# Phase 1 attention: Q and K operands padded to the full 64-row half with zeroed rows, the max/ones row moved to the end of the half, and two closing-schedule keys retuned

A Trainium2 kernel in raw Bass, reviewed for correctness before it was run.

## The reference

~~~python
import numpy as np
import jax
import jax.numpy as jnp
def _softmax(x, axis=-1):
    return jax.nn.softmax(x, axis=axis)
def _gelu(x):
    return jax.nn.gelu(x, approximate=True)
def _silu(x):
    return jax.nn.silu(x)
def _sigmoid(x):
    return jax.nn.sigmoid(x)
def _layernorm(x, axis=-1, eps=1e-05):
    m = jnp.mean(x, axis=axis, keepdims=True)
    v = jnp.var(x, axis=axis, keepdims=True)
    return (x - m) / jnp.sqrt(v + eps)
def _scatter_add(tgt, idx, src, axis=0):
    return tgt.at[idx].add(src)
def _segment_sum(src, seg, n):
    return jax.ops.segment_sum(src, seg, n)
kernel_name = 'mk_sandwich_d2_jaxref_r4_c20565'
def setup_inputs(seed: int=0):
    np.random.seed(seed)
    _w = jnp.asarray
    def _L0_attn_setup():
        import jax, jax.numpy as jnp
        import numpy as np
        import math
        B, T, D, H = (4, 512, 256, 16)
        HD = D // H
        ROPE_BASE = 10000.0
        def apply_rope(x):
            t, hd = (x.shape[2], x.shape[3])
            half = hd // 2
            theta = 1.0 / ROPE_BASE ** (jnp.arange(0, hd, 2, dtype=jnp.float32) / hd)
            pos = jnp.arange(1, t + 1, dtype=jnp.float32)
            ang = pos[:, None] * theta[None, :]
            ang = jnp.concatenate([ang, ang], axis=-1)
            sin, cos = (jnp.sin(ang), jnp.cos(ang))
            rot = jnp.concatenate([-x[..., half:], x[..., :half]], axis=-1)
            return x * cos[None, None, :, :] + rot * sin[None, None, :, :]
        key = jax.random.key(seed)
        ks = jax.random.split(key, 9)
        s = 1.0 / math.sqrt(D)
        return {'x': jax.random.normal(ks[0], (B, T, D), dtype=jnp.float32), 'Wq': jax.random.normal(ks[1], (D, D), dtype=jnp.float32) * s, 'bq': jax.random.normal(ks[2], (D,), dtype=jnp.float32) * 0.01, 'Wk': jax.random.normal(ks[3], (D, D), dtype=jnp.float32) * s, 'bk': jax.random.normal(ks[4], (D,), dtype=jnp.float32) * 0.01, 'Wv': jax.random.normal(ks[5], (D, D), dtype=jnp.float32) * s, 'bv': jax.random.normal(ks[6], (D,), dtype=jnp.float32) * 0.01, 'Wo': jax.random.normal(ks[7], (D, D), dtype=jnp.float32) * s, 'bo': jax.random.normal(ks[8], (D,), dtype=jnp.float32) * 0.01}
    _L0_attn_in = _L0_attn_setup()
    def _L0_ffn_setup():
        import jax, jax.numpy as jnp
        import numpy as np
        DIM = 256
        HIDDEN = 768
        SCALE = 1.0 / 127.0
        def _dequant(w_int, dtype):
            return w_int.astype(dtype) * jnp.asarray(SCALE, dtype)
        key = jax.random.key(seed)
        k_x, k_g, k_u, k_d = jax.random.split(key, 4)
        x = jax.random.normal(k_x, (4, 512, DIM), dtype=jnp.float32)
        w_gate = jax.random.randint(k_g, (HIDDEN, DIM), -127, 128, dtype=jnp.int32)
        w_up = jax.random.randint(k_u, (HIDDEN, DIM), -127, 128, dtype=jnp.int32)
        w_down = jax.random.randint(k_d, (DIM, HIDDEN), -127, 128, dtype=jnp.int32)
        return {'x': x, 'w_gate': w_gate, 'w_up': w_up, 'w_down': w_down}
    _L0_ffn_in = _L0_ffn_setup()
    def _L1_attn_setup():
        import jax, jax.numpy as jnp
        import numpy as np
        B, N, D = (2, 512, 256)
        H, DH = (16, 64)
        SOFTCLAMP = 50.0
        SCALE = DH ** (-0.5)
        key = jax.random.key(seed)
        ks = jax.random.split(key, 5)
        std = D ** (-0.5)
        return {'x': jax.random.normal(ks[0], (B, N, D), dtype=jnp.float32), 'Wq': jax.random.normal(ks[1], (H * DH, D), dtype=jnp.float32) * std, 'Wk': jax.random.normal(ks[2], (H * DH, D), dtype=jnp.float32) * std, 'Wv': jax.random.normal(ks[3], (H * DH, D), dtype=jnp.float32) * std, 'Wo': jax.random.normal(ks[4], (D, H * DH), dtype=jnp.float32) * std}
    _L1_attn_in = _L1_attn_setup()
    def _L1_ffn_setup():
        import jax, jax.numpy as jnp
        import numpy as np
        DIM = 256
        def _reference_tuple_inner(x, W_r, W_k, W_v, mu_r, mu_k):
            B, T, C = x.shape
            x_prev = jnp.concatenate([jnp.zeros((B, 1, C), x.dtype), x[:, :-1, :]], axis=1)
            xr = mu_r * x + (1.0 - mu_r) * x_prev
            xk = mu_k * x + (1.0 - mu_k) * x_prev
            r = jax.nn.sigmoid(jnp.einsum('btc,dc->btd', xr, W_r))
            k = jnp.einsum('btc,dc->btd', xk, W_k)
            k_act = jnp.square(jax.nn.relu(k))
            out = r * jnp.einsum('btc,dc->btd', k_act, W_v)
            new_state = x[:, -1, :]
            return (out, new_state)
        key = jax.random.key(seed)
        ks = jax.random.split(key, 6)
        B, T, C = (8, 512, DIM)
        x = jax.random.normal(ks[0], (B, T, C), dtype=jnp.float32)
        s = 1.0 / np.sqrt(C)
        W_r = jax.random.uniform(ks[1], (C, C), jnp.float32, -s, s)
        W_k = jax.random.uniform(ks[2], (C, C), jnp.float32, -s, s)
        W_v = jax.random.uniform(ks[3], (C, C), jnp.float32, -s, s)
        mu_r = jax.random.uniform(ks[4], (C,), jnp.float32)
        mu_k = jax.random.uniform(ks[5], (C,), jnp.float32)
        return {'x': x, 'W_r': W_r, 'W_k': W_k, 'W_v': W_v, 'mu_r': mu_r, 'mu_k': mu_k}
    _L1_ffn_in = _L1_ffn_setup()
    _d = {'L0_attn_x': _L0_attn_in['x'], 'L0_attn_Wq': _L0_attn_in['Wq'], 'L0_attn_bq': _L0_attn_in['bq'], 'L0_attn_Wk': _L0_attn_in['Wk'], 'L0_attn_bk': _L0_attn_in['bk'], 'L0_attn_Wv': _L0_attn_in['Wv'], 'L0_attn_bv': _L0_attn_in['bv'], 'L0_attn_Wo': _L0_attn_in['Wo'], 'L0_attn_bo': _L0_attn_in['bo'], 'L0_ffn_w_gate': _L0_ffn_in['w_gate'], 'L0_ffn_w_up': _L0_ffn_in['w_up'], 'L0_ffn_w_down': _L0_ffn_in['w_down'], 'L1_attn_Wq': _L1_attn_in['Wq'], 'L1_attn_Wk': _L1_attn_in['Wk'], 'L1_attn_Wv': _L1_attn_in['Wv'], 'L1_attn_Wo': _L1_attn_in['Wo'], 'L1_ffn_W_r': _L1_ffn_in['W_r'], 'L1_ffn_W_k': _L1_ffn_in['W_k'], 'L1_ffn_W_v': _L1_ffn_in['W_v'], 'L1_ffn_mu_r': _L1_ffn_in['mu_r'], 'L1_ffn_mu_k': _L1_ffn_in['mu_k']}
    _x0 = _d['L0_attn_x']
    _d['L0_attn_x'] = jax.random.normal(jax.random.fold_in(jax.random.key(seed), 1), (8, 512, 256), dtype=_x0.dtype)
    del _x0
    return _d
def reference(L0_attn_x, L0_attn_Wq, L0_attn_bq, L0_attn_Wk, L0_attn_bk, L0_attn_Wv, L0_attn_bv, L0_attn_Wo, L0_attn_bo, L0_ffn_w_gate, L0_ffn_w_up, L0_ffn_w_down, L1_attn_Wq, L1_attn_Wk, L1_attn_Wv, L1_attn_Wo, L1_ffn_W_r, L1_ffn_W_k, L1_ffn_W_v, L1_ffn_mu_r, L1_ffn_mu_k):
    def _L0_attn_ref(x, Wq, bq, Wk, bk, Wv, bv, Wo, bo):
        import jax, jax.numpy as jnp
        import numpy as np
        import math
        B, T, D, H = (4, 512, 256, 16)
        HD = D // H
        ROPE_BASE = 10000.0
        def apply_rope(x):
            t, hd = (x.shape[2], x.shape[3])
            half = hd // 2
            theta = 1.0 / ROPE_BASE ** (jnp.arange(0, hd, 2, dtype=jnp.float32) / hd)
            pos = jnp.arange(1, t + 1, dtype=jnp.float32)
            ang = pos[:, None] * theta[None, :]
            ang = jnp.concatenate([ang, ang], axis=-1)
            sin, cos = (jnp.sin(ang), jnp.cos(ang))
            rot = jnp.concatenate([-x[..., half:], x[..., :half]], axis=-1)
            return x * cos[None, None, :, :] + rot * sin[None, None, :, :]
        b, t, d = x.shape
        h, hd = (H, HD)
        q = x @ Wq.T + bq
        k = x @ Wk.T + bk
        v = x @ Wv.T + bv
        split = lambda z: z.reshape(b, t, h, hd).transpose(0, 2, 1, 3)
        q, k, v = (split(q), split(k), split(v))
        q = apply_rope(q)
        k = apply_rope(k)
        scale = math.sqrt(hd)
        att = jnp.einsum('bhqd,bhkd->bhqk', q, k) / scale
        mask = jnp.tril(jnp.ones((t, t), dtype=bool))
        att = jnp.where(mask[None, None, :, :], att, -jnp.inf)
        att = jax.nn.softmax(att, axis=-1)
        y = jnp.einsum('bhqk,bhkd->bhqd', att, v)
        y = y.transpose(0, 2, 1, 3).reshape(b, t, d)
        y = y @ Wo.T + bo
        return y
    def _L0_ffn_ref(x, w_gate, w_up, w_down):
        import jax, jax.numpy as jnp
        import numpy as np
        DIM = 256
        HIDDEN = 768
        SCALE = 1.0 / 127.0
        def _dequant(w_int, dtype):
            return w_int.astype(dtype) * jnp.asarray(SCALE, dtype)
        wg = _dequant(w_gate, x.dtype)
        wu = _dequant(w_up, x.dtype)
        wd = _dequant(w_down, x.dtype)
        gate = jnp.einsum('bsd,hd->bsh', x, wg)
        up = jnp.einsum('bsd,hd->bsh', x, wu)
        h = jax.nn.silu(gate) * up
        return jnp.einsum('bsh,dh->bsd', h, wd)
    def _L1_attn_ref(x, Wq, Wk, Wv, Wo):
        import jax, jax.numpy as jnp
        import numpy as np
        B, N, D = (2, 512, 256)
        H, DH = (16, 64)
        SOFTCLAMP = 50.0
        SCALE = DH ** (-0.5)
        b, n, _ = x.shape
        q = jnp.einsum('bnd,fd->bnf', x, Wq).reshape(b, n, H, DH).transpose(0, 2, 1, 3)
        k = jnp.einsum('bnd,fd->bnf', x, Wk).reshape(b, n, H, DH).transpose(0, 2, 1, 3)
        v = jnp.einsum('bnd,fd->bnf', x, Wv).reshape(b, n, H, DH).transpose(0, 2, 1, 3)
        sim = jnp.einsum('bhid,bhjd->bhij', q, k) * SCALE
        sim = SOFTCLAMP * jnp.tanh(sim / SOFTCLAMP)
        causal = jnp.tril(jnp.ones((n, n), dtype=bool))
        sim = jnp.where(causal, sim, jnp.finfo(sim.dtype).min)
        attn = jax.nn.softmax(sim, axis=-1)
        out = jnp.einsum('bhij,bhjd->bhid', attn, v)
        out = out.transpose(0, 2, 1, 3).reshape(b, n, H * DH)
        return jnp.einsum('bnf,df->bnd', out, Wo)
    def _L1_ffn_ref(x, W_r, W_k, W_v, mu_r, mu_k):
        import jax, jax.numpy as jnp
        import numpy as np
        DIM = 256
        def _reference_tuple_inner(x, W_r, W_k, W_v, mu_r, mu_k):
            B, T, C = x.shape
            x_prev = jnp.concatenate([jnp.zeros((B, 1, C), x.dtype), x[:, :-1, :]], axis=1)
            xr = mu_r * x + (1.0 - mu_r) * x_prev
            xk = mu_k * x + (1.0 - mu_k) * x_prev
            r = jax.nn.sigmoid(jnp.einsum('btc,dc->btd', xr, W_r))
            k = jnp.einsum('btc,dc->btd', xk, W_k)
            k_act = jnp.square(jax.nn.relu(k))
            out = r * jnp.einsum('btc,dc->btd', k_act, W_v)
            new_state = x[:, -1, :]
            return (out, new_state)
        return _reference_tuple_inner(x, W_r, W_k, W_v, mu_r, mu_k)[0]
    x = L0_attn_x
    x = x + _layernorm(_L0_attn_ref(_layernorm(x, axis=-1), L0_attn_Wq, L0_attn_bq, L0_attn_Wk, L0_attn_bk, L0_attn_Wv, L0_attn_bv, L0_attn_Wo, L0_attn_bo), axis=-1)
    x = x + _layernorm(_L0_ffn_ref(_layernorm(x, axis=-1), L0_ffn_w_gate, L0_ffn_w_up, L0_ffn_w_down), axis=-1)
    x = x + _layernorm(_L1_attn_ref(_layernorm(x, axis=-1), L1_attn_Wq, L1_attn_Wk, L1_attn_Wv, L1_attn_Wo), axis=-1)
    x = x + _layernorm(_L1_ffn_ref(_layernorm(x, axis=-1), L1_ffn_W_r, L1_ffn_W_k, L1_ffn_W_v, L1_ffn_mu_r, L1_ffn_mu_k), axis=-1)
    return x
_drawn_inputs = setup_inputs
def setup_inputs(seed=0):
    import zlib
    import numpy as np
    out = dict(_drawn_inputs(seed))
    spreads = {}
    factors = {'L0_attn_bq': 6.671, 'L0_attn_bk': 8.0}
    for name, (base, spread) in spreads.items():
        noise = np.random.default_rng([zlib.crc32(name.encode()), seed]).standard_normal(out[name].shape)
        drawn = base * np.exp(spread * noise) if base else spread * noise
        out[name] = jnp.asarray(drawn.astype(out[name].dtype))
    for name, factor in factors.items():
        out[name] = (out[name] * factor).astype(out[name].dtype)
    return out
~~~

## The kernel before

This version passed the check below.

Parts that the change does not touch are left out, as marked.

~~~python
import math
import numpy as np
import concourse.bass as bass
from concourse import mybir
from contextlib import ExitStack
from dataclasses import dataclass
F32 = mybir.dt.float32
F32R = mybir.dt.float32r
I32 = mybir.dt.int32
BF16 = mybir.dt.bfloat16
ALU = mybir.AluOpType
ACT = mybir.ActivationFunctionType
BATCH, T, D = 8, 512, 256
P = 128
NT = T // P
NC = D // P
EPS = 1e-5
BANK = 512
H0, HD0 = 16, 16
ROW0 = 64
KMAX = 3 * HD0
HID = 768
NM = HID // P
WSCALE = 1.0 / 127.0
H1, HD1 = 16, 64
F1 = H1 * HD1
NP1 = H1 // 2
CLAMP = 50.0
UNITS1 = ((0,), (3, 1), (2,))
OFF1 = (0, 640, 1024, 512)
ROWS1 = 1280
PAIRS = 8
PSLOTS = 3
SLOT = (0, 1, 2, 1, 0, 1, 2, 1)
UNITS = 5
MASKED = -1.0e30
# ... lines 37 to 41 left out
class Schedule:
# ... lines 43 to 51 left out
    def iteration(self, j, pieces):
        for piece in self.order:
            if piece[0] in pieces and (not isinstance(j, int) or self.present(j, piece)):
                pieces[piece[0]](j - self.shift[piece], *piece[1:])
    def loop(self):
# ... lines 57 to 60 left out
class Units:
# ... lines 62 to 93 left out
    def last_user(self, b, use):
        j, n = self.iteration(b, use), self.index[use] - len(self.units)
        while not isinstance(j, int) or j + n // len(self.order) >= self.schedule.first:
            last, it = self.order[n % len(self.order)], j + n // len(self.order)
            if not isinstance(it, int) or self.present(it, last):
                return n, it, last
            n -= len(self.units)
# ... lines 101 to 122 left out
PAIR_UNITS = ((0,), (3, 1), (2,))
MAX_UNITS = (((3, 0),), ((2, 0), (0, 3 * P)), ((1, 0),))
OFF0 = (0, 640, 1024, 512)
ROWS0 = 1280
SLOTS = 24
ROPES = 4
HALF0 = HD0 // 2
SPAN = 2 * P
FRONT = 2 * NC + NC
PLACED = 16 * 3 * 2
START_HEATS = 16
ROUND_HEATS = 3
END_HEATS = 9
VSTEP = HD0 + 1
VROW = H0 * VSTEP + 16
VONES = 256
DIRECT = NP1 - 2
HALVES = (slice(0, NT // 2), slice(NT // 2, NT))
def last_batch(i):
    return isinstance(i, int) and i == BATCH - 1
def split_terms(hi, lo, whi, wlo):
    return ((hi, whi), (lo, whi), (hi, wlo))
# ... lines 145 to 151 left out
def program(nc, a):
    x_mid = nc.dram_tensor("x_mid", (BATCH, T, D), F32, kind="Internal").ap()
    tok = lambda ap, i: ap[i].rearrange("(t p) d -> p t d", p=P)
    with ExitStack() as ctx:
        psum = ctx.enter_context(nc.psum_tensor("psum", [P, 8, BANK], F32))
        banks = [psum[:, b, :] for b in range(8)]
        ident = ctx.enter_context(nc.sbuf_tensor("ident", [P, P], F32))
        expo = ctx.enter_context(nc.sbuf_tensor("expo", [P, NT], F32))
        pool_holder = ctx.enter_context(nc.sbuf_tensor("l1_pool_holder", [P, NP1], F32))
# ... lines 161 to 185 left out
class Raw:
# ... lines 187 to 202 left out
    def split(self, pe, i, count):
        if isinstance(i, int) and i == 0:
            pe.wait_ge(self.low_done, count)
class Norm:
# ... lines 207 to 217 left out
    def statistics(self, dve, i, n, src, eps, half=None):
        nc = self.nc
        tiles = slice(0, NT) if half is None else HALVES[half]
        for t in range(tiles.start, tiles.stop):
            nc.vector.bn_stats(self.stats[:, t, :], src(t)).then_inc(self.stats_ready.sem, 1)
# ... lines 223 to 229 left out
    def gpsimd(self, pool, i, n, half=None):
        tiles = slice(0, NT) if half is None else HALVES[half]
        pool.wait_ge(self.var_ready.sem, self.var_ready.at(i, n + 1 + (half or 0)))
        self.nc.gpsimd.tensor_tensor(self.rstd[:, tiles], self.veps[:, tiles], self.expo[:, tiles],
# ... lines 234 to 251 left out
def phase1(nc, block, ctx, memory, a, x_mid, tok, banks, psum, ident, expo):
    def sb(name, shape, dt=F32):
        return memory.enter_context(nc.sbuf_tensor("l0_" + name, shape, dt))
    def sbr(name, shape, dt=F32):
        return memory.enter_context(nc.sbuf_tensor("l0_" + name, shape, dt, side="right"))
    def sem(name):
        return ctx.enter_context(nc.semaphore("l0_" + name))
# ... lines 259 to 268 left out
    sin = sb("sin", [P, T])
    qT = sb("qT", [P, PAIRS, T], F32R)
    kT = sb("kT", [P, PAIRS, T], F32R)
    probs = sb("probs", [P, PSLOTS, 2, ROWS0])
    v0 = sb("v0", [P, NT, VROW])
# ... lines 274 to 282 left out
    rows_of = sb("rows_of", [P, 2, P], BF16)
    rowmax = sb("rowmax", [P, NT, PAIRS // 2, 2, 2])
    rden = sb("rden", [P, NT, 4])
    pool_holder = sb("pool_holder", [P, PAIRS])
    norm_x = Norm(nc, sb, sig, expo, "x", 1)
    wgu = [sbr("wgu" + s, [P, NC, 2 * HID], F32R) for s in ("_hi", "_lo")]
# ... lines 289 to 295 left out
    with nc.sbuf_tensor("l0_staging", [P, 2 * NM, T], F32, side="right") as raw:
# ... lines 297 to 301 left out
    table = {
# ... lines 303 to 330 left out
        "att_T_hi": {(0,): 32.97, (1,): 33.27},
        "att_T_lo": {(0,): 32.43, (1,): 32.69},
        "o": {(0,): 34.97, (1,): 35.99},
        "o_out": {(0,): 33.18, (1,): 35.19},
# ... lines 335 to 354 left out
        "x2_rstd": {(): 56.52},
        "x2_norm": {(): 55.83},
        "x2": {(): 57.55},
        "store": {(): 66.71},
    }
    times = {(name, *which): time for name, entries in table.items() for which, time in entries.items()}
    schedule = Schedule(times, SLOTS)
    lo, hi = schedule.loop()
    loading_table = {
        "load": {(6,): 0, (7,): 0, (8,): 1.07, (9,): 1.69, (10,): 7.44, (11,): 9.65, (12,): 10.57, (13,): 12.7, (14,): 14.47, (15,): 14.65, (16,): 22.59, (17,): 22.88},
        "fetch": {(14,): 0, (15,): 0, (16,): 4.15, (17,): 4.79},
        "loaded": {(): 23.9},
        "warm": {(0,): 0, (1,): 0, (2,): 2.52, (3,): 6.3, (4,): 7.51, (5,): 10.86, (6,): 11.07, (7,): 11.82, (8,): 12.28, (9,): 13.75, (10,): 15.31, (11,): 16.34, (12,): 16.45, (13,): 16.97, (14,): 22.19, (15,): 23.9},
    }
    loading = {(name, *which): time for name, entries in loading_table.items() for which, time in entries.items()}
    def program(eng, pieces):
        for j in range(schedule.first, BATCH):
            if j == lo:
                with eng.Fori(lo, hi + 1) as i:
                    schedule.iteration(i, pieces)
            elif not lo < j <= hi:
                schedule.iteration(j, pieces) if j else start(pieces)
        tail_pieces[eng.engine] = pieces
    def start(pieces):
        timed = sorted([*times.items(), *loading.items()], key=lambda entry: round(entry[1] % SLOTS, 3))
        for piece, _ in timed:
            if piece[0] in pieces and (piece in loading or schedule.present(0, piece)):
                pieces[piece[0]](*(() if piece in loading else (-schedule.shift[piece],)), *piece[1:])
    tail_pieces = {}
# ... lines 384 to 401 left out
    rope_split = sig("rope_split", ROPES)
    placed = [sig("placed_" + which, ROPES // 2 * PLACED) for which in ("k", "q")]
    max_placed = sig("max_placed", 32 * 4)
    masked = sig("masked", 3 * PAIRS)
    rden_ready = sig("rden_ready", 4)
    o_normed = sig("o_normed", NT)
    x2_normed = sig("x2_normed", NT // 2)
    th_ready = sig("th_ready", NM)
    hid_hi = sig("hid_hi", NM)
    hid_split = sig("hid_split", NM)
    c_loaded = sem("c_loaded")
    consts = sem("consts")
    ones_placed = sem("ones_placed")
    plan = []
    for c in range(NC):
        for g in range(2):
            cols = slice(g * 2 * SPAN, (g + 1) * 2 * SPAN)
            plan.append((a["wqk"][c * P:(c + 1) * P, cols], wqk[0][:, c, cols], wqk[1][:, c, cols], False))
    for c in range(NC):
        plan.append((a["wv0"][c * P:(c + 1) * P, :], wv0[0][:, c, :], wv0[1][:, c, :], False))
    for c in range(NC):
        plan.append((a["wo"][c * P:(c + 1) * P, :], wo[0][:, c, :], wo[1][:, c, :], False))
    for c in range(NC):
        for g in range(2):
            cols = slice(g * HID, (g + 1) * HID)
            plan.append((a["wgu"][c * P:(c + 1) * P, cols], wgu[0][:, c, cols], wgu[1][:, c, cols], True))
    for m in range(NM):
        plan.append((a["wd"][m * P:(m + 1) * P, :], wd[0][:, m, :], wd[1][:, m, :], True))
    weights = Weights(nc, sem, plan, staging)
    def started(i):
        return not isinstance(i, int) or i > 0
    @block.sync
    def _(sp):
        sp.dma_start(xin[:], tok(a["x"], 0)).then_inc(x_loaded.sem, 16)
        for n in range(weights.slots):
            weights.load(sp, n)
        sp.wait_ge(consts, 6)
        for which in (0, 1):
            for half in range(2):
                row = ROW0 * which + KMAX
                sp.dma_start(kT[row:row + 1, 4 * half:4 * half + 4, 0:VONES].bitcast(F32),
                             v0[0:1, :, 0:VONES]).then_inc(ones_placed, 16)
                sp.dma_start(kT[row:row + 1, 4 * half:4 * half + 4, VONES:T].bitcast(F32),
                             v0[0:1, :, 0:T - VONES]).then_inc(ones_placed, 16)
        for n in range(weights.slots, weights.slots + FRONT):
            weights.load(sp, n)
        def place(i, u):
            split = rope_split.at(i, u + 1)
            split = split if isinstance(split, int) else sp.to_reg(split)
            if u % 2 == 0 and started(i):
                scored = (i - 1, "score", 4 * (u // 2) + 3, len(PAIR_UNITS) - 1, 1)
                ring_s.filled(sp, *scored)
            sp.wait_ge(rope_split.sem, split)
            hi, lo = roped
            dst, parts = ((kT, (hi, hi, lo)), (qT, (hi, lo, hi)))[u % 2]
            for k, part in enumerate(parts):
                for e in range(2):
                    row = ROW0 * e + k * HD0
                    sp.dma_start(dst[row:row + HD0, 4 * (u // 2):4 * (u // 2) + 4, :].bitcast(F32),
                                 part[ROW0 * e:ROW0 * e + ROW0, u % 2, :].bitcast(F32)).then_inc(placed[u % 2].sem, 16)
        def maxima(i, g):
            ring_s.freed(sp, i, "maxT", g)
            for e in range(2):
                row = ROW0 * e + KMAX
                sp.dma_start(qT[row:row + 1, 2 * g:2 * g + 2, :].bitcast(F32),
                             maxT[2 * e:2 * e + 2, :].bitcast(F32)).then_inc(max_placed.sem, 16)
        def load_x(i):
            if started(i):
                ring_d.filled(sp, i - 1, "x_T", NT // 2 - 1)
                sp.dma_start(xin[:], tok(a["x"], i)).then_inc(x_loaded.sem, 16)
        def store(i):
            sp.wait_ge(x2_ready.sem, x2_ready.at(i, 1))
            sp.dma_start(tok(x_mid, i), x1[:]).then_inc(x_stored.sem, 16)
        def residual(i):
            if started(i):
                sp.wait_ge(x_stored.sem, x_stored.at(i, 0))
            sp.dma_start(x1[:], tok(a["x"], i)).then_inc(res_loaded.sem, 16)
        program(sp, {"fetch": lambda n: weights.load(sp, n), "place": place, "maxima": maxima, "load_x": load_x, "store": store,
                     "residual": residual})
    @block.gpsimd
    def _(pool):
# ... lines 483 to 490 left out
        for h in range(2):
            eye = rows_of[:, h, ROW0 * h:ROW0 * h + ROW0]
            nc.gpsimd.affine_select(out=eye, in_=eye, compare_op=ALU.not_equal, fill=1.0, base=0,
                                    pattern=[[-1, ROW0]], channel_multiplier=1).then_inc(consts, 1)
        nc.gpsimd.affine_select(out=later[:], in_=later[:], compare_op=ALU.is_ge, fill=MASKED, base=-ROW0,
                                pattern=[[-1, P]], channel_multiplier=1).then_inc(consts, 1)
        pool.wait_ge(consts, 9)
        for h in range(2):
            eye = rows_of[:, h, ROW0 * h:ROW0 * h + ROW0]
            nc.gpsimd.affine_select(out=eye, in_=eye, compare_op=ALU.not_equal, fill=1.0, base=-ROW0,
                                    pattern=[[-1, ROW0]], channel_multiplier=1).then_inc(consts, 1)
        nc.gpsimd.memset(later[0:ROW0, :], 0.0).then_inc(consts, 1)
        pool.wait_ge(consts, 12)
        nc.gpsimd.affine_select(out=later[:], in_=later[:], compare_op=ALU.is_ge, fill=MASKED, base=0,
                                pattern=[[-1, P]], channel_multiplier=1).then_inc(consts, 1)
        nc.gpsimd.memset(pool_holder[:, 0:1], 0.0).then_inc(x2_ready.sem, 1)
        def rope_sum(i, u):
            ring_d.freed(pool, i, "rope", u)
            if u >= 2 or started(i):
                pool.wait_ge(placed[u % 2].sem, placed[u % 2].at(i, PLACED * (u // 2)))
            nc.gpsimd.tensor_tensor(roped[1][:, u % 2, :].bitcast(F32), straight[:], turned[:], ALU.add).then_inc(rope_ready.sem, 1)
        def rope_low(i, u):
            pool.wait_ge(rope_high.sem, rope_high.at(i, u + 1))
            nc.gpsimd.tensor_tensor(roped[1][:, u % 2, :], roped[1][:, u % 2, :].bitcast(F32), roped[0][:, u % 2, :].bitcast(F32),
                                    ALU.subtract).then_inc(rope_split.sem, 1)
        def mask(i, p):
            ring_s.freed(pool, i, "score", p, len(PAIR_UNITS) - 1, 1)
            hold(nc, pool_holder[:, p:p + 1], expo)
            flat = probs[:, SLOT[p], :, :].rearrange("p e c -> p (e c)")
            mask_heads(nc, flat.rearrange("p (n q) -> p n q", q=OFF0[1])[:, :, 0:P], masked)
            for kt in (3, 2):
                mask_heads(nc, probs[:, SLOT[p], :, OFF0[kt]:OFF0[kt] + P], masked)
        def hidden_low(i, m):
            pool.wait_ge(hid_hi.sem, hid_hi.at(i, m + 1))
            nc.gpsimd.tensor_tensor(hT[1][:, m, :], hid[:, m % 2, :], hT[0][:, m, :].bitcast(F32),
                                    ALU.subtract).then_inc(hid_split.sem, 1)
        def x2(i):
            pool.wait_ge(x2_normed.sem, x2_normed.at(i, NT // 2))
            ring_e.freed(pool, i, "down", 2)
            nc.gpsimd.tensor_tensor(x1[:], x1[:], x2n, ALU.add).then_inc(x2_ready.sem, 1)
        program(pool, {
            "x_rstd": lambda i: norm_x.gpsimd(pool, i, 0), "rope_sum": rope_sum, "rope_lo": rope_low, "mask": mask,
            "o_rstd": lambda i: norm_o.gpsimd(pool, i, 0), "x1_rstd": lambda i: norm_1.gpsimd(pool, i, 0),
            "hidden_lo": hidden_low, "x2_rstd": lambda i: norm_2.gpsimd(pool, i, 0), "x2": x2})
    @block.scalar
    def _(act):
        act.dma_start(b_v[:], a["b_v"]).then_inc(c_loaded, 16)
        act.dma_start(b_rope[:], a["b_rope"]).then_inc(c_loaded, 16)
        act.dma_start(b_o[:], a["b_o"].partition_broadcast(P)).then_inc(c_loaded, 16)
        act.dma_start(cos[:], a["cos"]).then_inc(c_loaded, 16)
        act.dma_start(sin[:], a["sin"]).then_inc(c_loaded, 16)
        for n in range(FRONT):
            weights.high(act, n)
# ... lines 544 to 560 left out
        def exponential(i, p, u):
            if u == 0 and p % 2 and (p >= 3 or started(i)):
                ring_d.filled(act, i if p >= 3 else i - 1, "pv", (p - 3) // 2 % 4)
            c0, c1 = u * BANK, min((u + 1) * BANK, ROWS0)
# ... lines 565 to 580 left out
        def gate(i, m):
# ... lines 582 to 584 left out
            nc.scalar.activation(gated[:, m % 2, :], ring_e.unit("gate", m), ACT.Tanh,
                                 scale=0.5 * WSCALE).then_inc(th_ready.sem, 1)
        program(act, {"load": lambda n: weights.high(act, n), "x_T_hi": x_T, "rope_hi": rope_high_part, "v_out": v,
                      "maxT_out": row_max, "exp": exponential,
                      "att_T_hi": y_T("att_T"), "x1_T_hi": y_T("x1_T"), "tanh": gate, "hidden_hi": hidden_high})
    @block.vector
    def _(dve):
        def x_stats(i):
            dve.wait_ge(x_loaded.sem, x_loaded.at(i, 16))
            norm_x.statistics(dve, i, 0, lambda t: xin[:, t, :], EPS)
        def x_norm(i):
            dve.wait_ge(norm_x.rstd_ready.sem, norm_x.rstd_ready.at(i, 1))
            for t in range(NT):
                norm_x.apply(xin[:, t, :], xin[:, t, :], t).then_inc(xn_ready.sem, 1)
        x_stats(0)
        weights.low(dve, 0)
        x_norm(0)
        for n in range(1, FRONT):
            weights.low(dve, n)
        dve.wait_ge(c_loaded, 80)
        dve.wait_ge(consts, 8)
        def later_batch(piece):
            return lambda i: piece(i) if started(i) else None
        def x_T(i, b):
            dve.wait_ge(xT_hi.sem, xT_hi.at(i, b + 1))
            cols = slice(2 * b * P, 2 * (b + 1) * P)
            ring_d.free(nc.vector.tensor_tensor(xT[1][:, :, cols], ring_d.unit("x_T", b)[:, :, 0:2 * P],
                                                   xT[0][:, :, cols].bitcast(F32), ALU.subtract), "x_T", b)
# ... lines 613 to 683 left out
        def x2_norm(i):
            dve.wait_ge(norm_2.rstd_ready.sem, norm_2.rstd_ready.at(i, 1))
            for t in range(NT):
# ... lines 687 to 689 left out
                else:
                    normed.then_inc(x2_normed.sem, 1)
        program(dve, {
            "load": lambda n: weights.low(dve, n), "x_stats": later_batch(x_stats), "x_norm": later_batch(x_norm), "x_T_lo": x_T, "roped": rope, "rmax": row_max,
            "pv_out": pv, "outT_norm": out_T, "att_T_lo": y_T("att_T"), "x1_T_lo": y_T("x1_T"), "o_out": o, "o_stats": o_stats,
            "o_norm": o_norm, "x1_stats": x1_stats, "x1_norm": x1_norm, "gated": gate, "hidden": hidden,
            "x2_stats": x2_stats, "x2_norm": x2_norm})
    @block.tensor
    def _(pe):
# ... lines 699 to 706 left out
        def rope(i, u):
            if u == 0:
                ring_d.freed(pe, i, "x_T", NT // 2 - 1)
            if not started(i):
                pe.wait_ge(weights.low_done, FRONT)
            ring_d.claim(pe, i, "rope", u)
# ... lines 713 to 717 left out
        def v(i, b):
            ring_s.claim(pe, i, "v", b)
            for t in (2 * b, 2 * b + 1):
                last = token_major(nc, ring_s.unit("v", b)[:, (t % 2) * D:(t % 2 + 1) * D], xT, wv0, t, slice(0, D), NC)
            ring_s.fill(last, "v", b)
        def row_max(i, a, k):
            if a % 4 == 0 and k == 0:
                for which in placed:
                    pe.wait_ge(which.sem, which.at(i, PLACED * (a // 4 + 1)))
            ring_d.claim(pe, i, "max", a, k)
            unit = ring_d.unit("max", a, k)
            for t, c0 in MAX_UNITS[k]:
                for e in range(2):
                    rows = slice(ROW0 * e, ROW0 * e + KMAX)
                    nc.tensor.matmul(unit[:, e, c0:c0 + (t + 1) * P], qT[rows, a, t * P:(t + 1) * P],
                                     kT[rows, a, 0:(t + 1) * P], start=(c0 == 0), stop=False)
            for t, c0 in MAX_UNITS[k]:
                for h in range(2):
                    for e in range(2):
                        rows = slice(ROW0 * e, ROW0 * e + ROW0)
                        c1 = c0 + t * P
                        last = nc.tensor.matmul(unit[:, e, c1 + ROW0 * h:c1 + P], rows_of[rows, h, :], later[rows, 0:P - ROW0 * h],
                                                start=False, stop=(t == MAX_UNITS[k][-1][0] and h == 1))
            ring_d.fill(last, "max", a, k)
        def max_T(i, g):
            ring_s.claim(pe, i, "maxT", g)
            ring_d.freed(pe, i, "max", 2 * g + 1, len(MAX_UNITS) - 1)
            for t in range(NT):
                last = nc.tensor.transpose(ring_s.unit("maxT", g)[0:4, t * P:(t + 1) * P],
                                           rowmax[:, t, g, :, :].rearrange("p e a -> p (e a)"), ident[:])
            ring_s.fill(last, "maxT", g)
        def score(i, p, u):
            if p == 0 and u == 0 and isinstance(i, int) and i == 0:
                pe.wait_ge(ones_placed, 128)
            if u == 0:
                pe.wait_ge(max_placed.sem, max_placed.at(i, 32 * (p // 2 + 1)))
            ring_s.claim(pe, i, "score", p, u, 0, also=[("score", p, u, 1)])
            for kt in PAIR_UNITS[u]:
                c0 = OFF0[kt] - u * BANK
                for e in range(2):
                    rows = slice(ROW0 * e, ROW0 * e + KMAX + 1)
                    last = nc.tensor.matmul(ring_s.unit("score", p, u, e)[:, c0:c0 + T - kt * P], kT[rows, p, kt * P:(kt + 1) * P],
                                            qT[rows, p, kt * P:T], start=True, stop=True)
                    if kt == PAIR_UNITS[u][-1]:
                        ring_s.fill(last, "score", p, u, e)
        def pv(i, g):
            ring_d.claim(pe, i, "pv", g)
            pe.wait_ge(masked.sem, masked.at(i, 3 * (2 * g + 2)))
            if g == 0:
                ring_s.freed(pe, i, "v", 1)
            for kt in range(NT):
                for j in range(4):
                    h, p = 4 * g + j, 2 * g + j // 2
# ... lines 771 to 791 left out
        def o(i, b):
            ring_e.claim(pe, i, "o", b)
            ring_e.freed(pe, i, "att_T", NC - 1)
            for t in (2 * b, 2 * b + 1):
                last = token_major(nc, ring_e.unit("o", b)[:, (t % 2) * D:(t % 2 + 1) * D], yT, wo, t, slice(0, D), NC)
            ring_e.fill(last, "o", b)
        def warm(n):
# ... lines 799 to 802 left out
        def hidden_half(name, k):
            def products(i, m):
                ring_e.claim(pe, i, name, m)
                if name == "gate" and m == 0:
                    ring_e.freed(pe, i, "x1_T", NC - 1)
                cols = slice(k * HID + m * P, k * HID + (m + 1) * P)
                ring_e.fill(width_major(nc, ring_e.unit(name, m), yT, wgu, cols, NC), name, m)
            return products
        def down(i, t):
            if t == 0:
                pe.wait_ge(hid_split.sem, hid_split.at(i, NM))
            if t % 2 == 0:
                ring_e.claim(pe, i, "down", t)
            last = token_major(nc, ring_e.unit("down", t // 2 * 2)[:, (t % 2) * D:(t % 2 + 1) * D], hT, wd, t, slice(0, D), NM)
            if t % 2:
                ring_e.fill(last, "down", t - 1)
        program(pe, {"warm": warm, "heat": warm_round, "loaded": lambda: pe.wait_ge(weights.low_done, len(plan)), "x_T": x_T, "rope": rope, "v": v,
                     "max": row_max, "maxT": max_T, "score": score, "pv": pv,
                     "outT": out_T, "att_T": y_T("att_T", att), "x1_T": y_T("x1_T", yn), "o": o, "gate": hidden_half("gate", 0),
                     "up": hidden_half("up", 1), "down": down})
    def placed_all(eng):
        for which in placed:
            eng.wait_ge(which.sem, which.at(BATCH, 0))
    end = BATCH - 1
    ended = Ended(
        roped=lambda eng: ring_d.filled(eng, end, "rope", ROPES - 1),
        projected=lambda eng: ring_s.filled(eng, end, "v", 1),
        placed=placed_all,
        scored=lambda eng: ring_s.filled(eng, end, "score", PAIRS - 1, len(PAIR_UNITS) - 1, 1),
        weighted=lambda eng: ring_d.filled(eng, end, "pv", 3),
        attended=lambda eng: ring_d.freed(eng, end, "outT", 3),
        score_freed=lambda eng: ring_s.freed(eng, end, "score", PAIRS - 1, len(PAIR_UNITS) - 1, 1),
        x1_ready=lambda eng: eng.wait_ge(x1_ready.sem, x1_ready.at(BATCH, 0)),
        up_done=lambda eng: ring_e.filled(eng, end, "up", NM - 1),
# ... lines 837 to 840 left out
def phase2(nc, block, ctx, memory, a, x_mid, tok, banks, psum, ident, expo, pool_holder, tail):
    def sb(name, shape, dt=F32):
        return memory.enter_context(nc.sbuf_tensor("l1_" + name, shape, dt))
    def sbr(name, shape, dt=F32):
        return memory.enter_context(nc.sbuf_tensor("l1_" + name, shape, dt, side="right"))
    def sem(name):
        return ctx.enter_context(nc.semaphore("l1_" + name))
    def sig(name, per):
        return Signal(sem(name), per)
    def split_weight(name, shape, side):
        place = memory.enter_context
        hi = place(nc.sbuf_tensor(f"l1_{name}_hi", shape, F32R, side=side))
        with nc.sbuf_tensor(f"l1_{name}_raw", shape, F32, side=side) as raw:
            pass
        return hi, place(nc.sbuf_tensor(f"l1_{name}_lo", shape, F32R, side=side)), raw
# ... lines 856 to 876 left out
    with ExitStack() as shared:
        mixk = [shared.enter_context(nc.sbuf_tensor("l1_mixk" + s, [P, NC, T], F32R, side="right")) for s in ("_hi", "_lo")]
# ... lines 879 to 947 left out
    }
    times = {(name, *which): time for name, entries in table.items() for which, time in entries.items()}
    schedule = Schedule(times, SLOTS)
    lo, hi = schedule.loop()
# ... lines 952 to 959 left out
    }
    prologue = {(name, *which): time for name, entries in prologue_table.items() for which, time in entries.items()}
    offset = 213.51
    closing_table = {
        "att_T": {(0, 7): 212.237, (1, 7): 214.093},
        "o": {(0, 7): 216.127, (1, 7): 216.303},
        "heat": {(0, 7): 216.772, (1, 7): 217.065, (2, 7): 217.358},
        "x1_T": {(0, 7): 220.507, (1, 7): 220.553},
        "gate": {(0, 7): 221.473, (1, 7): 221.973, (2, 7): 223.4, (3, 7): 224.543, (4, 7): 225.423, (5, 7): 226.31},
        "up": {(0, 7): 221.707, (1, 7): 222.007, (2, 7): 223.84, (3, 7): 224.807, (4, 7): 225.777, (5, 7): 226.38},
        "down": {(0, 7): 226.878, (1, 7): 226.906, (2, 7): 226.934, (3, 7): 226.962},
        "hidden": {(0, 7): 219.587, (1, 7): 219.936, (2, 7): 222.682, (3, 7): 223.325, (4, 6): 194.87, (4, 7): 223.968, (5, 6): 194.885, (5, 7): 224.87},
        "gated": {(0, 7): 219.413, (1, 7): 219.761, (2, 7): 221.59, (3, 7): 223.003, (4, 7): 223.647, (5, 6): 194.88, (5, 7): 224.58},
        "x2_stats": {(6,): 208.926, (7,): 225.598},
        "pv_out": {(3, 7): 209.957},
        "outT_norm": {(3, 7): 210.989},
        "x2_norm": {(6,): 211.504, (7,): 225.744},
        "att_T_lo": {(0, 7): 213.57, (1, 7): 214.39},
        "o_out": {(0, 7): 215.338, (1, 7): 215.465},
        "o_stats": {(7,): 215.593},
        "o_norm": {(7,): 216.457},
        "x1_stats": {(7,): 217.195},
        "x1_norm": {(7,): 217.933},
        "x1_T_lo": {(0, 7): 219.064, (1, 7): 219.239},
        "att_T_hi": {(0, 7): 215.017, (1, 7): 217.053},
        "x1_T_hi": {(0, 7): 222.627, (1, 7): 222.773},
        "tanh": {(0, 7): 223.257, (1, 7): 223.635, (2, 7): 223.805, (3, 7): 224.042, (4, 7): 224.68, (5, 7): 225.185},
        "hidden_hi": {(0, 7): 223.403, (1, 7): 223.72, (2, 7): 224.195, (3, 7): 224.347, (4, 7): 224.86, (5, 7): 225.385},
        "hidden_lo": {(0, 7): 223.947, (1, 7): 224.313, (2, 7): 224.68, (3, 7): 225.047, (4, 7): 225.413, (5, 7): 225.83},
        "x2_rstd": {(7,): 226.193},
# ... lines 990 to 992 left out
    }
    closing = {(name, *which): time for name, entries in closing_table.items() for which, time in entries.items()}
    def program(eng, pieces):
        own = tail_pieces[eng.engine]
        merged = [(closing.get((*piece, b), time), own, piece, b) for time, piece, b in tail_order]
        merged += [(time, pieces, piece, None) for piece, time in prologue.items()]
        merged += [(round(offset + j * SLOTS + schedule.place[piece], 3), pieces, piece, j - schedule.shift[piece])
                   for j in range(schedule.first, lo) for piece in schedule.order if schedule.present(j, piece)]
        for _, table, (name, *which), b in sorted(merged, key=lambda entry: entry[0]):
            if name in table:
                table[name](*(() if b is None else (b,)), *which)
        for j in range(lo, schedule.last + 1):
            if j == lo:
# ... lines 1006 to 1044 left out
    plan = []
    rows = lambda w: w.rearrange("(c p) d -> p c d", p=P)
    for name, dst, before in (("wv1", wv, ended.roped), ("wq1", wq, ended.placed), ("wk1", wk, ended.scored),
                              ("wo1", wo, ended.up_done), ("wrkv", wrkv, ended.down_done)):
        half = dst[0].shape[1] // 2
        for c in (slice(0, half), slice(half, 2 * half)):
            plan.append((rows(a[name])[:, c, :], dst[0][:, c, :], dst[1][:, c, :], dst[2][:, c, :], before))
    weights = Raw(nc, sem, plan)
    def started(i):
        return not isinstance(i, int) or i > 0
    def earlier(i, p):
        return (i, p - 2) if p >= 2 else (i - 1, p - 2 + NP1)
    @block.sync
    def _(sp):
# ... lines 1059 to 1064 left out
        def store(i):
            sp.wait_ge(x4_ready.sem, x4_ready.at(i, 1))
            tiles = HALVES[0] if last_batch(i) else slice(0, NT)
            sp.dma_start(tok(a["out"], i)[:, tiles, :], x3[:, tiles, :]).then_inc(x_stored.sem, 16)
        def store_b(i):
# ... lines 1070 to 1072 left out
        def residual(i):
# ... lines 1074 to 1077 left out
            sp.dma_start(x3[:], tok(x_mid, i)).then_inc(res_loaded.sem, 16)
        program(sp, {"load": lambda n: weights.load(sp, n), "load_x": load_x, "store": store, "store_b": store_b, "residual": residual})
        sp.wait_ge(x_stored.sem, x_stored.at(BATCH, 16))
    @block.gpsimd
    def _(pool):
        def mask(i, p):
            rows = probs[:, p % 2, :, :]
            pool.wait_ge(exped.sem, exped.at(i, 2 * p + 2))
            hold(nc, pool_holder[:, p:p + 1], expo)
            mask_heads(nc, rows.rearrange("p e c -> p (e c)").rearrange("p (n q) -> p n q", q=OFF1[1])[:, :, 0:P], masked)
            for kt in (3, 2):
                mask_heads(nc, rows[:, :, OFF1[kt]:OFF1[kt] + P], masked)
        def keys(i, p):
            if last_batch(i) and p >= DIRECT:
                return
            rows = probs[:, p % 2, :, :]
            tile0, tile1, tile2, tile3 = (rows[:, :, OFF1[kt]:OFF1[kt] + T - max(kt, 1) * P] for kt in range(NT))
            tile0 = rows[:, :, P:T]
            total = keysum[:, p % 2, :, :]
            if p >= 2 or started(i):
# ... lines 1098 to 1124 left out
        def rstd_b(norm):
            return lambda i: norm.gpsimd(pool, i, 0, 1) if last_batch(i) else None
        program(pool, {
            "constants": constants, "edge": edge, "x_rstd": lambda i: norm_x.gpsimd(pool, i, 0), "mask": mask, "sum": keys, "att_lo": att_low,
            "o_rstd": rstd(norm_o), "x3_rstd": rstd(norm_3), "x4_rstd": rstd(norm_4), "o_rstd_b": rstd_b(norm_o),
            "x3_rstd_b": rstd_b(norm_3), "x4_rstd_b": rstd_b(norm_4), "mix_lo": mixed})
    @block.scalar
    def _(act):
# ... lines 1133 to 1139 left out
        def v(i, h, b):
            if not started(i):
                ended.weighted(act)
            ring_s.filled(act, i, "v", h, b)
# ... lines 1144 to 1148 left out
        def score(i, p, u):
            if u == 0 and (p >= 2 or started(i)):
                before, q = earlier(i, p)
                ring_d.filled(act, before, "pv", q)
# ... lines 1153 to 1196 left out
        def key(i):
            ring_s.freed(act, i, "key")
            nc.scalar.activation(kact[0][:], relu[:], ACT.Square).then_inc(kact_hi.sem, 1)
        program(act, {"small": small, "high": lambda n: weights.high(act, n), "x_T_hi": x_T, "v_out": v, "qk_hi": projected,
                      "tanh": score, "exp": exponential, "att_hi": att_high, "x3_T_out": x3_T, "mix_hi": mixed,
                      "r_out": receptance, "key_out": relu_key, "kact_hi": key, "x3_T_out_b": x3_T_b})
    @block.vector
    def _(dve):
# ... lines 1205 to 1211 left out
        def x_T(i, b):
            dve.wait_ge(xT_hi.sem, xT_hi.at(i, b + 1))
            cols = slice(2 * b * P, 2 * (b + 1) * P)
            ring_d.free(nc.vector.tensor_tensor(xT[1][:, :, cols], ring_d.unit("x_T", b).rearrange("p (c q) -> p c q", c=NC),
                                                xT[0][:, :, cols].bitcast(F32), ALU.subtract), "x_T", b)
# ... lines 1217 to 1248 left out
        def o_norm(i):
            o_norm_tiles(i, 1, HALVES[0] if last_batch(i) else slice(0, NT))
        def o_norm_b(i):
            if last_batch(i):
# ... lines 1253 to 1264 left out
        def x3_norm(i):
            x3_norm_tiles(i, 1, HALVES[0] if last_batch(i) else slice(0, NT))
        def x3_norm_b(i):
            if last_batch(i):
                x3_norm_tiles(i, 2, HALVES[1])
        def mixed(i, c):
            ring_s.freed(dve, i, "x3_T")
            if not started(i):
                dve.wait_ge(c_loaded, 16)
                dve.wait_ge(consts, 2)
# ... lines 1275 to 1289 left out
        def gate_tiles(i, tiles):
            rows = slice(tiles.start // 2, tiles.stop // 2)
            return nc.vector.scalar_tensor_tensor(out=xn[:, tiles, :].rearrange("p t d -> p (t d)"),
                                                  in0=sig_r[:, tiles, :].rearrange("p t d -> p (t d)"), scalar=1.0,
# ... lines 1294 to 1472 left out
def kernel(**inputs):
# ... lines 1474 to 1479 left out
    arrays = {
# ... lines 1481 to 1487 left out
        "cos": np.tile(np.repeat(cos.T, 4, axis=0), (4, 1)), "sin": np.tile(np.repeat(np.concatenate([-sin.T, sin.T]), 4, axis=0), (2, 1)),
# ... lines 1489 to 1495 left out
    a = {k[3:]: nc.dram_tensor(k, v.shape, mybir.dt.from_np(v.dtype), kind="ExternalInput").ap() for k, v in arrays.items()}
    a["out"] = nc.dram_tensor("out_x", (BATCH, T, D), F32, kind="ExternalOutput").ap()
# ... lines 1498 to 1500 left out
~~~

## The change

Each head's Q and K operands hold three 16-row split terms plus one row that carries the negated row maximum against ones. The change moves that extra row from row 48 to row 63 of each 64-row half and zero-fills rows 48 to 62, so the score products contract all 64 rows and the row-max products contract 63 without changing any value. The Vector engine clears `kT` once at the start, GpSimd clears `qT` in two halves, and new semaphores `k_cleared` and `q_cleared` hold the sync queue's placements until the clears are done. Two `att_T_lo` entries of the closing order are also moved earlier to suit the new timing.

~~~diff
--- before.py
+++ after.py
@@ -18,8 +18,9 @@
 BANK = 512
 H0, HD0 = 16, 16
 ROW0 = 64
 KMAX = 3 * HD0
+KLAST = ROW0 - 1
 HID = 768
 NM = HID // P
 WSCALE = 1.0 / 127.0
 H1, HD1 = 16, 64
@@ -363,8 +364,9 @@
     loading_table = {
         "load": {(6,): 0, (7,): 0, (8,): 1.07, (9,): 1.69, (10,): 7.44, (11,): 9.65, (12,): 10.57, (13,): 12.7, (14,): 14.47, (15,): 14.65, (16,): 22.59, (17,): 22.88},
         "fetch": {(14,): 0, (15,): 0, (16,): 4.15, (17,): 4.79},
         "loaded": {(): 23.9},
+        "clear": {(): 0},
         "warm": {(0,): 0, (1,): 0, (2,): 2.52, (3,): 6.3, (4,): 7.51, (5,): 10.86, (6,): 11.07, (7,): 11.82, (8,): 12.28, (9,): 13.75, (10,): 15.31, (11,): 16.34, (12,): 16.45, (13,): 16.97, (14,): 22.19, (15,): 23.9},
     }
     loading = {(name, *which): time for name, entries in loading_table.items() for which, time in entries.items()}
     def program(eng, pieces):
@@ -411,8 +413,9 @@
     hid_split = sig("hid_split", NM)
     c_loaded = sem("c_loaded")
     consts = sem("consts")
     ones_placed = sem("ones_placed")
+    k_cleared, q_cleared = sem("k_cleared"), sem("q_cleared")
     plan = []
     for c in range(NC):
         for g in range(2):
             cols = slice(g * 2 * SPAN, (g + 1) * 2 * SPAN)
@@ -435,11 +438,12 @@
         sp.dma_start(xin[:], tok(a["x"], 0)).then_inc(x_loaded.sem, 16)
         for n in range(weights.slots):
             weights.load(sp, n)
         sp.wait_ge(consts, 6)
+        sp.wait_ge(k_cleared, 1)
         for which in (0, 1):
             for half in range(2):
-                row = ROW0 * which + KMAX
+                row = ROW0 * which + KLAST
                 sp.dma_start(kT[row:row + 1, 4 * half:4 * half + 4, 0:VONES].bitcast(F32),
                              v0[0:1, :, 0:VONES]).then_inc(ones_placed, 16)
                 sp.dma_start(kT[row:row + 1, 4 * half:4 * half + 4, VONES:T].bitcast(F32),
                              v0[0:1, :, 0:T - VONES]).then_inc(ones_placed, 16)
@@ -451,8 +455,10 @@
             if u % 2 == 0 and started(i):
                 scored = (i - 1, "score", 4 * (u // 2) + 3, len(PAIR_UNITS) - 1, 1)
                 ring_s.filled(sp, *scored)
             sp.wait_ge(rope_split.sem, split)
+            if u % 2 == 1 and not started(i):
+                sp.wait_ge(q_cleared, u // 2 + 1)
             hi, lo = roped
             dst, parts = ((kT, (hi, hi, lo)), (qT, (hi, lo, hi)))[u % 2]
             for k, part in enumerate(parts):
                 for e in range(2):
@@ -461,9 +467,9 @@
                                  part[ROW0 * e:ROW0 * e + ROW0, u % 2, :].bitcast(F32)).then_inc(placed[u % 2].sem, 16)
         def maxima(i, g):
             ring_s.freed(sp, i, "maxT", g)
             for e in range(2):
-                row = ROW0 * e + KMAX
+                row = ROW0 * e + KLAST
                 sp.dma_start(qT[row:row + 1, 2 * g:2 * g + 2, :].bitcast(F32),
                              maxT[2 * e:2 * e + 2, :].bitcast(F32)).then_inc(max_placed.sem, 16)
         def load_x(i):
             if started(i):
@@ -503,8 +509,11 @@
         pool.wait_ge(consts, 12)
         nc.gpsimd.affine_select(out=later[:], in_=later[:], compare_op=ALU.is_ge, fill=MASKED, base=0,
                                 pattern=[[-1, P]], channel_multiplier=1).then_inc(consts, 1)
         nc.gpsimd.memset(pool_holder[:, 0:1], 0.0).then_inc(x2_ready.sem, 1)
+        nc.gpsimd.memset(qT[:, 0:PAIRS // 2, :].bitcast(F32), 0.0).then_inc(q_cleared, 1)
+        def clear():
+            nc.gpsimd.memset(qT[:, PAIRS // 2:PAIRS, :].bitcast(F32), 0.0).then_inc(q_cleared, 1)
         def rope_sum(i, u):
             ring_d.freed(pool, i, "rope", u)
             if u >= 2 or started(i):
                 pool.wait_ge(placed[u % 2].sem, placed[u % 2].at(i, PLACED * (u // 2)))
@@ -527,9 +536,9 @@
         def x2(i):
             pool.wait_ge(x2_normed.sem, x2_normed.at(i, NT // 2))
             ring_e.freed(pool, i, "down", 2)
             nc.gpsimd.tensor_tensor(x1[:], x1[:], x2n, ALU.add).then_inc(x2_ready.sem, 1)
-        program(pool, {
+        program(pool, {"clear": clear,
             "x_rstd": lambda i: norm_x.gpsimd(pool, i, 0), "rope_sum": rope_sum, "rope_lo": rope_low, "mask": mask,
             "o_rstd": lambda i: norm_o.gpsimd(pool, i, 0), "x1_rstd": lambda i: norm_1.gpsimd(pool, i, 0),
             "hidden_lo": hidden_low, "x2_rstd": lambda i: norm_2.gpsimd(pool, i, 0), "x2": x2})
     @block.scalar
@@ -595,8 +604,9 @@
         def x_norm(i):
             dve.wait_ge(norm_x.rstd_ready.sem, norm_x.rstd_ready.at(i, 1))
             for t in range(NT):
                 norm_x.apply(xin[:, t, :], xin[:, t, :], t).then_inc(xn_ready.sem, 1)
+        nc.vector.memset(kT[:].bitcast(F32), 0.0).then_inc(k_cleared, 1)
         x_stats(0)
         weights.low(dve, 0)
         x_norm(0)
         for n in range(1, FRONT):
@@ -727,9 +737,9 @@
             ring_d.claim(pe, i, "max", a, k)
             unit = ring_d.unit("max", a, k)
             for t, c0 in MAX_UNITS[k]:
                 for e in range(2):
-                    rows = slice(ROW0 * e, ROW0 * e + KMAX)
+                    rows = slice(ROW0 * e, ROW0 * e + KLAST)
                     nc.tensor.matmul(unit[:, e, c0:c0 + (t + 1) * P], qT[rows, a, t * P:(t + 1) * P],
                                      kT[rows, a, 0:(t + 1) * P], start=(c0 == 0), stop=False)
             for t, c0 in MAX_UNITS[k]:
                 for h in range(2):
@@ -754,9 +764,9 @@
             ring_s.claim(pe, i, "score", p, u, 0, also=[("score", p, u, 1)])
             for kt in PAIR_UNITS[u]:
                 c0 = OFF0[kt] - u * BANK
                 for e in range(2):
-                    rows = slice(ROW0 * e, ROW0 * e + KMAX + 1)
+                    rows = slice(ROW0 * e, ROW0 * e + ROW0)
                     last = nc.tensor.matmul(ring_s.unit("score", p, u, e)[:, c0:c0 + T - kt * P], kT[rows, p, kt * P:(kt + 1) * P],
                                             qT[rows, p, kt * P:T], start=True, stop=True)
                     if kt == PAIR_UNITS[u][-1]:
                         ring_s.fill(last, "score", p, u, e)
@@ -973,9 +983,9 @@
         "x2_stats": {(6,): 208.926, (7,): 225.598},
         "pv_out": {(3, 7): 209.957},
         "outT_norm": {(3, 7): 210.989},
         "x2_norm": {(6,): 211.504, (7,): 225.744},
-        "att_T_lo": {(0, 7): 213.57, (1, 7): 214.39},
+        "att_T_lo": {(0, 7): 212.385, (1, 7): 213.98},
         "o_out": {(0, 7): 215.338, (1, 7): 215.465},
         "o_stats": {(7,): 215.593},
         "o_norm": {(7,): 216.457},
         "x1_stats": {(7,): 217.195},
~~~

## The check

The check is the build for the chip, then a run in the instruction-level simulator with its race detector on. The run must end, and the outputs must be finite and agree with the reference within bounds. The ways it can end:

A. it passes
B. a data race: two accesses to the same memory (SBUF, PSUM or DRAM) that nothing orders, a PSUM bank conflict among them
C. a semaphore race: a wait that different increments can meet, or an increment or clear that is not ordered with a wait and can change what the wait sees
D. deadlock or hang: instructions wait on each other for ever, whether the build finds the cycle, the simulator stops, or the run times out
E. NaN or inf turns up in an output or on the way
F. wrong values: finite, but they differ from the reference by more than the check allows
G. a read of memory that was never written or still holds another tile's data, or an access out of bounds
H. the build refuses the kernel: no space, an operand or instruction that the hardware rules do not allow, or a check of the builder such as low-precision accumulation
I. the chip stops the program with an error

## The review, before the run

**Rows and layout.** `place` writes rows `ROW0*e + k*HD0` for k = 0..2, which are 0–47 and 64–111. The ones and maxima rows are now `ROW0*e + KLAST`, which are 63 and 127. Rows 48–62 and 112–126 are written only by the memsets. Scores read `ROW0*e` to `ROW0*e + ROW0`, so they cover the three terms, 15 zero rows and the max/ones row. Row maxima read 63 rows and stop before row 63, so a stale maximum or the ones cannot enter. The products gain only 0·0 terms, so values are unchanged.

**`kT` clear.** `nc.vector.memset(kT[:].bitcast(F32), 0.0)` is the first instruction of the Vector program and waits on nothing. SP does `sp.wait_ge(k_cleared, 1)` before the ones DMAs, and every `place` follows on the same queue. PE waits on `placed` before row maxima, and on `ones_placed` at 128 (8 DMAs × 16) before the first score. The chain DVE → SP → DMA → PE orders the zero rows with their readers.

**`qT` clear.** GpSimd increments `q_cleared` to 1 after pairs 0–3 in its preamble, and to 2 in `clear` for pairs 4–7. For batch 0, `place` waits for `u // 2 + 1`:
- u = 1 needs 1 and writes pairs 0–3.
- u = 3 needs 2 and writes pairs 4–7.

Both increments come from one engine in order, as the partial waits on `consts` already rely on. `maxima(0, g)` writes row 63 only after row maxima that needed those placements, so the memset cannot erase it.

**Later batches.** The clears run once and nothing overwrites the zero rows during phase 1. Reuse of row 63 still rests on `ring_s.filled(sp, *scored)` in `place` for the previous batch, with `maxima` following it. Phase 2 reuse is still gated by `ended.scored` and `ended.placed`.

**Dispatch of `clear`.** The entry `"clear": {(): 0}` gives the key `("clear",)` in `loading`, so `start` calls it without arguments. Only GpSimd's table has the name. At key 0 it sorts to the front of the j = 0 pass. It would hang only if `place(0, 3)` ran in an earlier pass. With the attention transposes near 33 and eight pairs of exponentials before them, `place(0, 3)` likely belongs at a positive time.

**Uninitialised reads.** Without the clears, rows 48–62 would be NaN. Both tensors are covered in full: all 128 partitions, pairs 0–3 and 4–7.

**Build rules.** Both memsets start at partition 0 and span all partitions. A contraction of 63 or 64 rows from row 0 or 64 stays in the same two row tiles, and an odd count (49) was already used. `bitcast(F32)` on the DMA destinations was accepted before. The Trainium skill's DMA page says a float32r destination always casts, which explains that form. What remains is whether a builder check objects to a plain fp32 memset feeding an `F32R` matmul operand. Zero is exact, but this kernel's shown code has no compute-engine precedent. Two more semaphores are unlikely to exhaust the 256 on the core, of which some are reserved.

**Closing order.** `att_T_lo` for batch 7 moves from 213.57 to 212.385 and from 214.39 to 213.98 on the Vector engine. It waits for `att_T_hi`, at 215.017 and 217.053 in ScalarE's order. If a phase 2 Vector piece that was jumped over (an input norm, say) feeds a ScalarE piece before 215.017, the two engines deadlock. The keys are not one clock. `x1_T_lo` at 219.064 against `x1_T_hi` at 222.627 leaves 3.56, and `gated` against `tanh` leaves 3.84. The new gaps of 2.63 and 3.07 fit that lag better than the old 1.45 and 2.66. `outT_norm` (210.989) and `x2_norm` (211.504) still precede. The phase 2 keys in the window are not shown, so this place deserves the least trust.

**PSUM and numerics.** Banks, start flags and ring claims are untouched.

Chances: A 70%, B 4%, C 2%, D 10%, E 1%, F 2%, G 2%, H 8%, I 1%.

Forecast: A.

## The result

The version passed the check. It also gave the right result on a Trainium2 chip.

## Which parts matter

Each of these was run through the same check:

- the change without its part at lines 507 to 531 (from `def rope_sum(i, u):`) of the kernel before: deadlocked ("DeadlockException: Deadlock detected! / simulate(): machine quiescent with 30 timeline(s) still parked — deadlock: /   core 0 I-1884: parked on SemWait { wait: SyncWait { sync_type: semaphore, id: 116, ant_name: Some("l0_d_full"), wait_mode: sem_ge_imm, wait_value: Some(6), wait_reg: None }, receive_overhead_ns: 7 }")
- the change without its part at lines 599 to 731 (from `x_stats(0)`) of the kernel before: deadlocked ("DeadlockException: Deadlock detected! / simulate(): machine quiescent with 32 timeline(s) still parked — deadlock: /   core 0 I-1881: parked on SemWait { wait: SyncWait { sync_type: semaphore, id: 157, ant_name: Some("l0_w_hi"), wait_mode: sem_ge_imm, wait_value: Some(9), wait_reg: None }, receive_overhead_ns: 7 }")

## Why

The version passes because the new rows are fully written, ordered before every reader, and add only zero terms.

**Who fills the new rows.** `place` writes rows 0–47 and 64–111. The ones and the maxima now go to rows 63 and 127 (`ROW0 * e + KLAST`). Rows 48–62 and 112–126 come from the memsets alone. One memset covers all of `kT`; two cover `qT`, pairs 0–3 and pairs 4–7. A memset limited to one head's half would leave unwritten bytes under the score product, which reads `ROW0 * e` to `ROW0 * e + ROW0`. The simulator holds those as NaN. That slip was not run.

**`kT`: clear before placement.** `sp.wait_ge(k_cleared, 1)` stands on the sync queue before the ones DMAs and before every `place`. The run without lines 599 to 731 drops the `kT` memset and puts row maxima back to 48 rows. It deadlocks on `l0_w_hi` at 9, and the count fits. `fetch` starts at weight 14 and `FRONT` is 6, so `weights.slots` should be 8. In code order the sync queue issues weights 0–7, then meets the wait, then would issue weight 8. The ninth high part therefore never comes, and its waiter stays parked behind the sync queue.

**`qT`: two halves, two counts.** For batch 0, `sp.wait_ge(q_cleared, u // 2 + 1)` asks for 1 at u = 1 and 2 at u = 3. These match the pairs that each `place` writes. The run without lines 507 to 531 drops both `qT` memsets and deadlocks. Nothing then raises `q_cleared`, so the sync queue stops in `place` at u = 1. The first row maximum on PE waits for 96 on both `placed` semaphores, and `rope_sum` at u = 3 waits for 96 on the second. The count on the second, which `place` at u = 1 would raise, cannot come, so neither wait is met. The printed waiter is on `l0_d_full` at 6. The tool names no engine, and which use of the ring is the sixth cannot be read from the printed lines.

The first half has to be cleared early. `rope_sum` at u = 3 on GpSimd waits for the DMAs of `place` at u = 1, which wait for `q_cleared` at 1. A first memset placed behind that `rope_sum` would close a cycle. The code has it in GpSimd's preamble, and `clear` at key 0 opens the j = 0 pass. The late order was not run.

**Row maxima stop at 63.** `slice(ROW0 * e, ROW0 * e + KLAST)` leaves out the ones and the maxima. Reading 64 rows would take in the previous batch's maximum. In batch 0 the first row maxima would also read the ones without a wait on `ones_placed` itself, because the one printed wait on `ones_placed` is in `score`. Not run.

**Values.** Each added row gives 0·0 to the score and to the maximum. The pass confirms the values. It also shows that the builder accepts an fp32 memset through `bitcast(F32)` on an `F32R` matmul operand.

**Not settled.** Both runs removed increments and left the waits, so they show that the waits are live. They do not show what a run with neither clears nor waits would give. The two new `att_T_lo` keys were never run apart from the rest. The pass shows that the new Vector order does not deadlock, not that it was needed.

## On a chip

The result says that the version also gave the right result on a Trainium2 chip, so little is left open for that run. Queue order alone would not have been enough: the Trainium skill's page "DMA: Bandwidth & Descriptors" says that issue order on a queue does not mean the data has landed. The new orderings rest on semaphores in the code (`k_cleared`, `q_cleared`, `placed`, `ones_placed`) and on the sync queue stopping at an unmet wait, not on one DMA landing before another on its queue.

## The review in hindsight

The forecast was right. The deciding step was following each clear through its chain: "DVE → SP → DMA → PE orders the zero rows with their readers", and the matching of `u // 2 + 1` to the two halves of `qT`. Both deadlocked runs confirm that these waits really hold the sync queue.

Two points were thinner than the conclusion. The closing order was defended by saying that the new gaps "fit that lag better than the old". That is an argument from similar offsets, not a check of which Vector piece was jumped over. The keys in that window are left out above, so the doubt was fairly kept, and the 10% on D covered it.

The review also did not state why the first `qT` half has to be cleared before `rope_sum` at u = 3. `rope_sum` at u = 3 waits on `placed[1]`, which depends on `q_cleared` through `place` at u = 1. Both lines are printed, and together they make the position of the first memset a deadlock question, not only an initialisation question.

## What to carry to other kernels

When an operand is padded, list every row that the widened read covers and find one writer for each, then check that the padding cannot change the sum. For each new clear, find the wait that holds back the first overwriting DMA, and count its increments against that wait: here two runs, each with one operand's clears removed and the waits left in, deadlocked. Also check that no instruction ahead of a clear on its own engine waits, through other engines, for that clear.
